# A change to a kernel

A Trainium2 kernel in Tile. Each change is traced through the code before it is run; then its result is given, and at the end why.

## The inputs

From the reference program:

~~~python
kernel_name = 'mk_recurrent_d2_jaxref_r8_3aa6dd'
~~~

The reference program's inputs, by name, type and shape:

~~~text
L0_attn_x: float32 [4, 1024, 128]
L0_attn_w_kqv: float32 [128, 384]
L0_ffn_gate_w1: float32 [128, 128]
L0_ffn_gate_b1: float32 [128]
L0_ffn_gate_w2: float32 [8, 128]
L0_ffn_gate_b2: float32 [8]
L0_ffn_W1: float32 [512, 128]
L0_ffn_b1: float32 [512]
L0_ffn_W2: float32 [128, 512]
L0_ffn_b2: float32 [128]
L0_ffn_TW1: float32 [8, 512, 128]
L0_ffn_Tb1: float32 [8, 512]
L0_ffn_TW2: float32 [8, 128, 512]
L0_ffn_Tb2: float32 [8, 128]
L1_attn_Wq: float32 [128, 128]
L1_attn_bq: float32 [128]
L1_attn_Wk: float32 [128, 128]
L1_attn_bk: float32 [128]
L1_attn_Wv: float32 [128, 128]
L1_attn_bv: float32 [128]
L1_attn_Wo: float32 [128, 128]
L1_attn_bo: float32 [128]
L1_attn_rel_bias_table: float32 [32, 16]
L1_attn_grep_W: float32 [8, 8]
L1_attn_grep_b: float32 [8]
L1_attn_grep_a: float32 [1, 16, 1, 1]
L1_ffn_w1_w: float32 [512, 128]
L1_ffn_w1_s: float32 [512]
L1_ffn_w2_w: float32 [512, 128]
L1_ffn_w2_s: float32 [512]
L1_ffn_h1_w: float32 [512, 512]
L1_ffn_h1_s: float32 [512]
L1_ffn_h2_w: float32 [512, 512]
L1_ffn_h2_s: float32 [512]
L1_ffn_w3_w: float32 [128, 512]
L1_ffn_w3_s: float32 [128]
~~~

## The kernel

This version passes the check below.

~~~python
import math
from contextlib import ExitStack
import numpy as np
import concourse.bass as bass
import concourse.tile as tile
from concourse import mybir
from concourse._compat import with_exitstack
F32 = mybir.dt.float32
AF = mybir.ActivationFunctionType
ALU = mybir.AluOpType
AX = mybir.AxisListType
PSUM = bass.MemoryType.PSUM
P = 128
B, S, D = 4, 1024, 128
H, HD = 16, 8
W = 64
F = 512
FC = F // P
E = 8
U = 512
L = 128
NEG = -1.0e30
LIMIT = 60.0
C_ID, C_MP, C_SEL, C_EXP, C_TOT, C_TOF = np.cumsum([0, 128, 4, 64, 256, 128]).tolist()
C_N = C_TOF + 128
VEC = {}
for _name, _n in (
    ("gb1", 1), ("gb2", 8), ("b1", 4), ("b2", 1), ("bq", 1), ("bk", 1), ("bv", 1), ("bo", 1),
    ("gW", 8), ("gb", 8), ("ga", 1), ("pb", 4), ("w1s", 4), ("w2s", 4), ("h1s", 4), ("h2s", 4), ("w3s", 1),
):
    VEC[_name] = (sum(n for _, n in VEC.values()), _n)
V_N = sum(n for _, n in VEC.values())
def constants():
    c = np.zeros((P, C_N), np.float32)
    p = np.arange(P)
    c[:, C_ID:C_ID + P] = np.eye(P)
    g = np.arange(4)
    c[:, C_MP:C_MP + 4] = (p[:, None] % 32) // 8 == g
    r = np.arange(32)
    for half in range(2):
        c[:, C_SEL + 32 * half:C_SEL + 32 * half + 32] = r[None, :] == 16 * half + p[:, None] // 8
        c[:, C_EXP + P * half:C_EXP + P * half + P] = (p[:, None] % 32) == 16 * half + p[None, :] // 8
    tot = np.tile((r[None, :] // 8 == g[:, None]).reshape(1, P), (P, 1))
    c[:, C_TOT:C_TOT + P] = tot
    c[:, C_TOF:C_TOF + P] = tot * (p[:, None] < W)
    x = (2.0 ** 8) ** (1.0 / H)
    slopes = np.array([1.0 / x ** (i + 1) for i in range(H)], np.float32)
    q = np.arange(P)
    key = np.where((p[:, None] >= W) & (q[None, :] < W), p[:, None] - P, p[:, None])
    dist = q[None, :] - key
    seen = (dist >= 0) & (dist <= W)
    bias = np.where(seen[:, None, :], -slopes[None, :, None] * dist[:, None, :].astype(np.float32), np.float32(NEG))
    return c, np.ascontiguousarray(bias.astype(np.float32).reshape(P, H * P))
@with_exitstack
def block_kernel(ctx: ExitStack, tc: tile.TileContext, a: dict, out: bass.AP):
    nc = tc.nc
    PE, DVE, ACT, POOL = nc.tensor, nc.vector, nc.scalar, nc.gpsimd
    const = ctx.enter_context(tc.tile_pool(name="const", bufs=1))
    main = ctx.enter_context(tc.tile_pool(name="main", bufs=1))
    tmp = ctx.enter_context(tc.tile_pool(name="tmp", bufs=2))
    ps = ctx.enter_context(tc.tile_pool(name="ps", bufs=1, space=PSUM))
    def bank(shape=(P, 512)):
        return ps.tile(list(shape), F32, tag="M", name="ps_M", bufs=3)
    def four(shape):
        return ps.tile(list(shape), F32, tag="S", name="ps_S", bufs=1)
    def t2k():
        return tmp.tile([P, 512], F32, tag="t2k", name="t2k", bufs=4)
    def small(shape, tag):
        return tmp.tile(list(shape), F32, tag=tag, name=tag)
    x = main.tile([P, B, S], F32, tag="x", name="x")
    g1 = main.tile([P, B, S], F32, tag="g1", name="g1")
    xt = [g1[:, b, :].rearrange("p (i d) -> p i d", d=P) for b in range(B)]
    cst = const.tile([P, C_N], F32, tag="cst", name="cst")
    vec = const.tile([P, V_N], F32, tag="vec", name="vec")
    wqkv = const.tile([P, 3 * D], F32, tag="wqkv", name="wqkv")
    wg = const.tile([P, D + E], F32, tag="wg", name="wg")
    bias = const.tile([P, 4, 4, P], F32, tag="bias", name="bias")
    w1 = const.tile([P, F], F32, tag="w1", name="w1")
    w2 = const.tile([P, F], F32, tag="w2", name="w2")
    e8 = const.tile([E, 1 + F + D], F32, tag="e8", name="e8")
    wa = const.tile([P, 4 * D], F32, tag="wa", name="wa")
    nba = const.tile([P, 2], F32, tag="nba", name="nba")
    gsel = const.tile([P, 2, 2, 32], F32, tag="gsel", name="gsel")
    ssel = const.tile([P, 2, 32], F32, tag="ssel", name="ssel")
    nc.scalar.dma_start(out=g1[:, 0, 0:U], in_=a["xt"][:, 0:U])
    nc.sync.dma_start(out=wqkv, in_=a["wqkv"])
    nc.sync.dma_start(out=cst, in_=a["const"])
    nc.scalar.dma_start(out=g1[:, 0, U:S], in_=a["xt"][:, U:S])
    nc.sync.dma_start(out=vec, in_=a["vec"])
    nc.sync.dma_start(out=wg, in_=a["wg"])
    nc.scalar.dma_start(out=bias.rearrange("p j g q -> p (j g q)"), in_=a["bias"])
    nc.sync.dma_start(out=e8, in_=a["e8"])
    nc.sync.dma_start(out=w1, in_=a["w1"])
    nc.sync.dma_start(out=w2, in_=a["w2"])
    def v(name, i=0, n=1):
        at = VEC[name][0] + i
        return vec[:, at:at + n]
    ident = cst[:, C_ID:C_ID + P]
    mpart = cst[:, C_MP:C_MP + 4]
    sel = cst[:, C_SEL:C_SEL + 64].rearrange("p (g c) -> p g c", g=2)
    expand = cst[:, C_EXP:C_EXP + 256].rearrange("p (g c) -> p g c", g=2)
    totals = [cst[:, at:at + P].rearrange("p (g c) -> p g c", g=4) for at in (C_TOT, C_TOF)]
    xn = main.tile([P, B, S], F32, tag="xn", name="xn")
    vb = main.tile([P, 24 + 9 * 512], F32, tag="vb", name="vb")
    DVE.memset(vb[:, 0:2328], 0.0)
    POOL.memset(vb[:, 2328:24 + 9 * 512], 0.0)
    slots = vb[:, 24:24 + 9 * 512].rearrange("p (m h q) -> p m h q", m=9, h=H)[:, :, :, 0:HD]
    def tokens(u):
        b, c = u // 2, (u % 2) * U
        return b, slice(c, c + U)
    def ln_stats(src):
        stats = small([P, 4, 6], "stats")
        mv = small([P, 4, 2], "mv")
        for i in range(4):
            DVE.bn_stats(stats[:, i, :], src[:, i, :])
        for i in range(4):
            DVE.bn_aggr(mv[:, i, :], stats[:, i, :])
        rstd = small([P, 4], "rstd")
        POOL.tensor_scalar(rstd, mv[:, :, 1], 1e-5, None, ALU.add)
        POOL.tensor_tensor(rstd, rstd, power, ALU.pow)
        nt = tmp.tile([P, 4, P], F32, tag="nt", name="nt", bufs=2)
        for i in range(4):
            DVE.tensor_scalar(nt[:, i, :], src[:, i, :], mv[:, i, 0:1], rstd[:, i:i + 1], ALU.subtract, ALU.mult)
        return nt
    def ln_in(u):
        return ln_stats(xt[u // 2][:, 4 * (u % 2):4 * (u % 2) + 4, :])
    def ln_mid(u):
        b, cx = tokens(u)
        turned = ps.tile([P, 4, P], F32, tag="O", name="ps_T")
        for i in range(4):
            PE.transpose(turned[:, i, :], x[:, b, cx.start + i * P:cx.start + (i + 1) * P], ident)
        return ln_stats(turned)
    def ln_back(u, nt):
        b, cx = tokens(u)
        back = bank()
        for i in range(4):
            PE.transpose(back[:, i * P:(i + 1) * P], nt[:, i, :], ident)
        ACT.copy(xn[:, b, cx], back)
    power = const.tile([P, 4], F32, tag="power", name="power")
    POOL.memset(power, -0.5)
    sq = tmp.tile([P, 2 * D], F32, tag="t2k", name="sq", bufs=4)
    DVE.tensor_tensor(sq, wqkv[:, 0:2 * D], wqkv[:, 0:2 * D], ALU.mult)
    nrm = small([P, 2 * H], "nrm")
    DVE.tensor_reduce(nrm, sq.rearrange("p (h d) -> p h d", d=HD), AX.X, ALU.add)
    one = small([P, 1], "one")
    POOL.memset(one, 1.0)
    fp = bank()
    PE.matmul(fp[0:1, 0:2 * H], lhsT=one, rhs=nrm, start=True, stop=True)
    fs = small([1, 2 * H], "fs")
    DVE.tensor_copy(fs, fp[0:1, 0:2 * H])
    fh = small([1, H], "fh")
    DVE.tensor_tensor(fh, fs[:, 0:H], fs[:, H:2 * H], ALU.mult)
    fm = small([1, 1], "fm")
    DVE.tensor_reduce(fm, fh, AX.X, ALU.max)
    flag = tmp.tile([1, 1], mybir.dt.int32, tag="flag", name="flag")
    DVE.tensor_scalar(flag, fm, LIMIT * LIMIT / D, None, ALU.is_lt)
    for u in range(2):
        ln_back(u, ln_in(u))
    def program(exact):
        st = ExitStack()
        l1w = st.enter_context(tc.tile_pool(name="l1w", bufs=1))
        ffn = st.enter_context(tc.tile_pool(name="ffn", bufs=1))
        atp = ExitStack()
        at = atp.enter_context(tc.tile_pool(name="at", bufs=1, side="right"))
        twp = ExitStack()
        tw = twp.enter_context(tc.tile_pool(name="tw", bufs=3, side="right"))
        def big(shape=(P, 4, 4, P)):
            return ffn.tile(list(shape), F32, tag="big", name="big", bufs=6)
        mixed = {}
        def stream(b):
            parts = []
            for name in ("tw1", "tw2"):
                for i in range(E // 2):
                    m = tw.tile([P, 2, F], F32, tag="tw", name="tw")
                    nc.sync.dma_start(out=m.rearrange("p e f -> p (e f)"), in_=a[name][:, 2 * i * F:2 * (i + 1) * F])
                    parts.append(m)
            return parts
        def gates_a(b, hs, i):
            hp = bank()
            PE.matmul(hp, lhsT=wg[:, 0:D], rhs=xn[:, b, i * U:(i + 1) * U], start=True, stop=True)
            junk = t2k()
            ACT.activation(junk, hp, AF.Relu, bias=v("gb1"), accum_out=hs[:, i:i + 1])
        def gates_b(hs):
            hsum = small([P, 1], "hsum")
            DVE.tensor_tensor(hsum, hs[:, 0:1], hs[:, 1:2], ALU.add)
            hrep = small([P, P], "hrep")
            DVE.tensor_copy(hrep, hsum.to_broadcast([P, P]))
            gp = bank()
            PE.matmul(gp[:, 0:E], lhsT=hrep, rhs=wg[:, D:D + E], start=True, stop=True)
            gr = small([P, E], "gr")
            DVE.scalar_tensor_tensor(gr, gp[:, 0:E], 1.0 / S, v("gb2", 0, E), ALU.mult, ALU.add)
            gtp = bank()
            PE.matmul(gtp[0:E, 0:1], lhsT=wg[:, D:D + E], rhs=hsum, start=True, stop=True)
            gt = small([E, 1], "gt")
            DVE.scalar_tensor_tensor(gt, gtp[0:E, 0:1], 1.0 / S, e8[:, 0:1], ALU.mult, ALU.add)
            return gr, gt
        def gates_c(b, h):
            gr, gt = h
            bp = bank()
            for c in range(FC + 1):
                PE.matmul(bp[:, c:c + 1], lhsT=e8[:, 1 + c * P:1 + (c + 1) * P], rhs=gt, start=True, stop=True)
            mb = at.tile([P, FC + 1], F32, tag="mb", name="mb", bufs=2)
            DVE.tensor_tensor(mb, bp[:, 0:FC + 1], v("b1", 0, FC + 1), ALU.add)
            own = [at.tile([P, F], F32, tag=f"mw{j}", name=f"mw{j}", bufs=2) for j in range(2)]
            mixed[b] = (own[0], own[1], mb)
        def mix(b, h, parts):
            gr, _ = h
            for m, base, more in ((mixed[b][0], w1, parts[0:4]), (mixed[b][1], w2, parts[4:8])):
                for e in range(E):
                    DVE.scalar_tensor_tensor(m, more[e // 2][:, e % 2, :], gr[:, e:e + 1], base if e == 0 else m, ALU.mult, ALU.add)
                    yield
        def mix_first(h, parts):
            gr, _ = h
            diag = big((P, E, P))
            POOL.tensor_tensor(
                diag,
                ident.unsqueeze(1).to_broadcast([P, E, P]),
                gr.unsqueeze(2).to_broadcast([P, E, P]),
                ALU.mult,
            )
            for m, base, more in ((mixed[0][0], w1, parts[0:4]), (mixed[0][1], w2, parts[4:8])):
                mp = bank()
                PE.matmul(mp, lhsT=ident, rhs=base, start=True, stop=False)
                for e in range(E):
                    PE.matmul(mp, lhsT=diag[:, e, :], rhs=more[e // 2][:, e % 2, :], start=False, stop=(e == E - 1))
                    if e == 3:
                        yield
                ACT.copy(m, mp)
                yield
        keys = {"k": at.tile([P, W + U], F32, tag="k", name="k")}
        def qkv(u):
            b, cx = tokens(u)
            mp = four((P, 4, U))
            qp, kp, vp = mp[:, 0, :], mp[:, 1, :], mp[:, 2, :].rearrange("p (t d) -> p t d", t=4)
            PE.matmul(qp, lhsT=wqkv[:, D:2 * D], rhs=xn[:, b, cx], start=True, stop=True)
            qm = at.tile([P, 4, U], F32, tag="qm", name="qm")
            for g in range(4):
                ACT.activation(qm[:, g, :], qp, AF.Copy, scale=mpart[:, g:g + 1])
            PE.matmul(kp, lhsT=wqkv[:, 0:D], rhs=xn[:, b, cx], start=True, stop=True)
            k = keys["k"]
            if u % 2 == 0:
                POOL.memset(k[:, 0:W], 0.0)
                POOL.memset(slots[W:P, 0], 0.0)
            else:
                POOL.tensor_copy(k[:, 0:W], k[:, U:U + W])
                POOL.tensor_copy(slots[W:P, 0], slots[W:P, 8])
            DVE.tensor_scalar(k[:, W:W + U], kp, 1.0 / math.sqrt(D), None, ALU.mult)
            for t in range(4):
                PE.matmul(vp[:, t, :], lhsT=xn[:, b, cx.start + t * P:cx.start + (t + 1) * P], rhs=wqkv[:, 2 * D:3 * D], start=True, stop=True)
            src = vp.rearrange("p t (h d) -> p t h d", h=H)
            for rows, first in ((slice(0, W), 0), (slice(0, W), 1), (slice(W, P), 1), (slice(W, P), 2)):
                ACT.copy(slots[rows, first:first + 7:2], src[rows])
            keys["q"] = qm
        def scores(u, t):
            k, qm = keys["k"], keys["q"]
            sp = four((P, 4, 4, P))
            def mm(j, rows, key, q0, n):
                r = slice(32 * j, 32 * j + 32)
                PE.matmul(
                    sp[rows, j, :, q0:q0 + n],
                    lhsT=k[r, key:key + W],
                    rhs=qm[r, :, t * P + q0:t * P + q0 + n],
                    start=True,
                    stop=True,
                )
            for j in range(4):
                mm(j, slice(0, W), W + t * P, 0, P)
                mm(j, slice(W, P), t * P, 0, W)
            for j in range(4):
                mm(j, slice(W, P), P + t * P, W, W)
            pr = big()
            DVE.tensor_tensor(pr, sp, bias, ALU.add)
            if exact:
                if u % 2 == 0 and t == 0:
                    POOL.memset(pr[W:P, :, :, 0:W], NEG)
                for j in range(4):
                    tp = bank((P, 4, P))
                    for g in range(4):
                        PE.transpose(tp[:, g, :], pr[:, j, g, :], ident)
                    mx = small([P, 4], "mx")
                    DVE.tensor_reduce(mx, tp, AX.X, ALU.max)
                    less = t2k().rearrange("p (g k) -> p g k", g=4)
                    DVE.tensor_tensor(less, tp, mx.unsqueeze(2).to_broadcast([P, 4, P]), ALU.subtract)
                    tb = bank((P, 4, P))
                    for g in range(4):
                        PE.transpose(tb[:, g, :], less[:, g, :], ident)
                    DVE.tensor_copy(pr[:, j, :, :], tb)
            ACT.activation(pr, pr, AF.Exp)
            return pr
        def weighted(u, t, pr, s):
            op = ps.tile([P, 2, P], F32, tag="O", name="ps_O")
            for i in range(2):
                qs = slice(W * i, W * i + W)
                at0 = 24 + 512 * (2 * t + i)
                for g in range(4):
                    for j in range(4):
                        PE.matmul(
                            op[32 * j:32 * j + 32, 0, qs],
                            lhsT=vb[:, at0 + 128 * j + 24 * g:at0 + 128 * j + 24 * g + 32],
                            rhs=pr[:, j, g, qs],
                            start=(g == 0),
                            stop=(g == 3),
                        )
            spans = ((slice(0, P), 0),)
            if u % 2 == 0 and t == 0:
                spans = ((slice(0, W), 1), (slice(W, P), 0))
            for qs, first in spans:
                for g in range(4):
                    for j in range(4):
                        PE.matmul(
                            op[32 * j:32 * j + 32, 1, qs],
                            lhsT=totals[first][:, g, :],
                            rhs=pr[:, j, g, qs],
                            start=(g == 0),
                            stop=(g == 3),
                        )
            inv = small([P, P], "inv")
            DVE.reciprocal(inv, op[:, 1, :])
            DVE.tensor_tensor(s[:, t * P:(t + 1) * P], op[:, 0, :], inv, ALU.mult)
        def hid0(u):
            b, cx = tokens(u)
            m1, _, mb = mixed[b]
            hid = big((P, FC, U))
            for c in range(FC):
                hp = bank()
                PE.matmul(hp, lhsT=m1[:, c * P:(c + 1) * P], rhs=xn[:, b, cx], start=True, stop=True)
                ACT.activation(hid[:, c, :], hp, AF.Gelu_apprx_tanh, bias=mb[:, c:c + 1])
            return hid
        def out0(u, hid):
            b, _ = tokens(u)
            _, m2, mb = mixed[b]
            op = bank()
            for c in range(FC):
                PE.matmul(op, lhsT=m2[:, c * P:(c + 1) * P], rhs=hid[:, c, :], start=(c == 0), stop=(c == FC - 1))
            g = t2k()
            ACT.activation(g, op, AF.Silu, bias=mb[:, FC:FC + 1])
            return g
        def residual(u, g, s):
            b, cx = tokens(u)
            POOL.tensor_tensor(g, g, s, ALU.mult)
            POOL.tensor_tensor(x[:, b, cx], x[:, b, cx], g, ALU.add)
        wt = {}
        for name, shape in (("w1", [P, F]), ("w2", [P, F]), ("h1", [P, FC, F]), ("h2", [P, FC, F]), ("w3", [P, FC, D])):
            wt[name] = l1w.tile(shape, F32, tag=f"l1{name}", name=f"l1{name}")
        def load_l1():
            for name, w in wt.items():
                flat = w if len(w.shape) == 2 else w.rearrange("p c f -> p (c f)")
                nc.sync.dma_start(out=flat, in_=a["l1" + name])
        def gated(u):
            b, cx = tokens(u)
            hid = big((P, FC, U))
            for c in range(FC):
                p1, p2 = bank(), bank()
                PE.matmul(p1, lhsT=wt["w1"][:, c * P:(c + 1) * P], rhs=xn[:, b, cx], start=True, stop=True)
                PE.matmul(p2, lhsT=wt["w2"][:, c * P:(c + 1) * P], rhs=xn[:, b, cx], start=True, stop=True)
                sl = t2k()
                ACT.activation(sl, p1, AF.Silu, scale=v("w1s", c))
                DVE.scalar_tensor_tensor(hid[:, c, :], p2, v("w2s", c), sl, ALU.mult, ALU.mult)
                yield hid
        def hidden(name, hid):
            new = big((P, FC, U))
            for c in range(FC):
                hp = bank()
                for i in range(FC):
                    PE.matmul(hp, lhsT=wt[name][:, i, c * P:(c + 1) * P], rhs=hid[:, i, :], start=(i == 0), stop=(i == FC - 1))
                ACT.activation(new[:, c, :], hp, AF.Gelu, scale=v(name + "s", c))
                yield new
        def out1(u, hid):
            b, cx = tokens(u)
            op = bank()
            for i in range(FC):
                PE.matmul(op, lhsT=wt["w3"][:, i, :], rhs=hid[:, i, :], start=(i == 0), stop=(i == FC - 1))
            ACT.activation(g1[:, b, cx], op, AF.Silu, scale=v("w3s"))
        def every(steps):
            for r in steps:
                pass
            return r
        def attend(sl, pool):
            cx = slice(sl * L, (sl + 1) * L)
            hl = L // 2
            q, k, vv = (pool.tile([P, B, L], F32, tag=f"a{m}", name=f"a{m}", bufs=n) for m, n in zip("qkv", (1, 1, 2)))
            for i, (m, bm) in enumerate(((q, "bq"), (k, "bk"), (vv, "bv"))):
                mp = bank((P, B, L))
                for t in range(B):
                    PE.matmul(mp[:, t, :], lhsT=wa[:, i * D:(i + 1) * D], rhs=xn[:, t, cx], start=True, stop=True)
                if i == 1:
                    DVE.tensor_scalar(m, mp, v(bm), None, ALU.add)
                else:
                    ACT.activation(m, mp, AF.Identity, bias=v(bm))
            pd = big((P, B, B, L))
            for s in range(B):
                eng = DVE if s % 2 == 0 else POOL
                eng.tensor_tensor(pd[:, s], q, k[:, s, :].unsqueeze(1).to_broadcast([P, B, L]), ALU.mult)
            yield
            gp = bank((P, 2, hl))
            for gi in range(2):
                for half in range(2):
                    for t in range(B):
                        PE.matmul(
                            gp[32 * t:32 * t + 32, gi, :],
                            lhsT=gsel[:, gi, half, :],
                            rhs=q[:, t, half * hl:(half + 1) * hl],
                            start=(half == 0),
                            stop=(half == 1),
                        )
            gate = pool.tile([P, 2, hl], F32, tag="gate", name="gate")
            for gi in range(2):
                ACT.activation(gate[:, gi, :], gp[:, gi, :], AF.Exp, scale=-1.0, bias=nba[:, gi:gi + 1])
            DVE.tensor_scalar(gate, gate, 1.0, None, ALU.add)
            DVE.reciprocal(gate, gate)
            ga = pool.tile([P, hl], F32, tag="ga", name="ga")
            DVE.tensor_scalar(ga, gate[:, 1, :], v("ga"), -1.0, ALU.mult, ALU.add)
            DVE.tensor_tensor(ga, ga, gate[:, 0, :], ALU.mult)
            DVE.tensor_scalar(ga, ga, 2.0, None, ALU.add)
            gb = pool.tile([P, B, hl], F32, tag="gb", name="gb")
            POOL.tensor_tensor(
                gb,
                ga.unsqueeze(1).to_broadcast([P, B, hl]),
                v("pb", 0, B).unsqueeze(2).to_broadcast([P, B, hl]),
                ALU.mult,
            )
            yield
            sp = bank((P, B, hl))
            for s in range(B):
                for half in range(2):
                    for t in range(B):
                        PE.matmul(
                            sp[32 * t:32 * t + 32, s, :],
                            lhsT=ssel[:, half, :],
                            rhs=pd[:, s, t, half * hl:(half + 1) * hl],
                            start=(half == 0),
                            stop=(half == 1),
                        )
            pr = pool.tile([P, B, hl], F32, tag="apr", name="apr")
            m2 = pool.tile([P, 2, hl], F32, tag="m2", name="m2")
            m1 = pool.tile([P, hl], F32, tag="m1", name="m1")
            DVE.tensor_tensor(pr, sp, gb, ALU.add)
            DVE.tensor_tensor(m2, pr[:, 0:2, :], pr[:, 2:4, :], ALU.max)
            DVE.tensor_tensor(m1, m2[:, 0, :], m2[:, 1, :], ALU.max)
            DVE.tensor_tensor(pr, pr, m1.unsqueeze(1).to_broadcast([P, B, hl]), ALU.subtract)
            ACT.activation(pr, pr, AF.Exp)
            DVE.tensor_tensor(m2, pr[:, 0:2, :], pr[:, 2:4, :], ALU.add)
            DVE.tensor_tensor(m1, m2[:, 0, :], m2[:, 1, :], ALU.add)
            DVE.reciprocal(m1, m1)
            DVE.tensor_tensor(pr, pr, m1.unsqueeze(1).to_broadcast([P, B, hl]), ALU.mult)
            yield
            ep = four((P, B, B, L))
            for s in range(B):
                for half in range(2):
                    for t in range(B):
                        rows = slice(32 * t, 32 * t + 32)
                        PE.matmul(
                            ep[:, t, s, half * hl:(half + 1) * hl],
                            lhsT=expand[rows, half, :],
                            rhs=pr[rows, s, :],
                            start=True,
                            stop=True,
                        )
            pv = big((P, B, B, L))
            DVE.tensor_tensor(pv, ep, vv.unsqueeze(1).to_broadcast([P, B, B, L]), ALU.mult)
            POOL.tensor_tensor(pv[:, :, 0:2, :], pv[:, :, 0:2, :], pv[:, :, 2:4, :], ALU.add)
            acc = xn[:, :, cx]
            POOL.tensor_tensor(acc, pv[:, :, 0, :], pv[:, :, 1, :], ALU.add)
            yield
            op = bank((P, B, L))
            PE.matmul(op, lhsT=wa[:, 3 * D:4 * D], rhs=acc, start=True, stop=True)
            y = t2k().rearrange("p (t l) -> p t l", t=B)
            DVE.scalar_tensor_tensor(y, op, v("bo"), g1[:, :, cx], ALU.add, ALU.mult)
            POOL.tensor_tensor(y, y, x[:, :, cx], ALU.add)
            nc.sync.dma_start(out=out.rearrange("p (b s) -> p b s", b=B)[:, :, cx], in_=y)
            yield
        def unit(u, s, fills):
            def fill():
                for step in next(gaps):
                    step()
            gaps = iter(fills)
            pr, fh = None, None
            for c, fh in enumerate(gated(u - 1)):
                if c == 1:
                    fill()
            if s is not None:
                pr = scores(u, 0)
            fill()
            t = 0
            for name in ("h1", "h2"):
                for c, new in enumerate(hidden(name, fh)):
                    if c % 2 and s is not None:
                        weighted(u, t, pr, s)
                        t += 1
                        if t < 4:
                            pr = scores(u, t)
                    fill()
                fh = new
            out1(u - 1, fh)
        parts = stream(0)
        hs = small([P, 2], "hs")
        for i in range(2):
            gates_a(0, hs, i)
        qkv(0)
        h = gates_b(hs)
        gates_c(0, h)
        for b in range(1, B):
            nc.sync.dma_start(out=g1[:, b, :], in_=a["xt"][:, b * S:(b + 1) * S])
        nc.sync.dma_start(out=x.rearrange("p b s -> p (b s)"), in_=a["x"])
        load_l1()
        nc.sync.dma_start(out=wa, in_=a["wa"])
        s = at.tile([P, U], F32, tag="s", name="s")
        mixing = mix_first(h, parts)
        pr = scores(0, 0)
        next(mixing)
        for t in range(4):
            if t < 3:
                new = scores(0, t + 1)
            weighted(0, t, pr, s)
            pr = new
            next(mixing, None)
            if t == 0:
                gw = small([P, 2], "gw")
                DVE.tensor_reduce(gw, v("gW", 0, 8).rearrange("p (g j) -> p g j", g=2), AX.X, ALU.add)
                DVE.tensor_reduce(nba, v("gb", 0, 8).rearrange("p (g j) -> p g j", g=2), AX.X, ALU.add, negate=True)
                for gi in range(2):
                    POOL.tensor_scalar(gsel[:, gi, :, :], sel, gw[:, gi:gi + 1], None, ALU.mult)
                POOL.tensor_scalar(ssel, sel, HD ** -0.5, None, ALU.mult)
                nts = [ln_in(2), ln_in(3)]
            if t == 1:
                ln_back(2, nts[0])
            if t == 2:
                ln_back(3, nts[1])
        hid = hid0(0)
        residual(0, out0(0, hid), s)
        att = []
        for u in range(1, 8):
            b = u // 2
            if u == 7:
                twp.close()
                l1a = atp.enter_context(tc.tile_pool(name="l1a", bufs=1, side="right"))
                att = [attend(sl, l1a) for sl in range(8)]
            s = at.tile([P, U], F32, tag="s", name="s")
            qkv(u)
            nt = ln_mid(u - 1)
            hid = hid0(u)
            g = out0(u, hid)
            ln_back(u - 1, nt)
            if att:
                next(att[0])
            fills = [[] for _ in range(10)]
            state = {}
            if u == 7:
                order = {0: (0,), 1: (0, 1), 2: (1,), 3: (1,), 4: (0, 2), 5: (2,), 6: (1, 2), 7: (3,), 8: (2, 3), 9: (3,)}
                for i, who in order.items():
                    fills[i] = [lambda w=w: next(att[w]) for w in who]
            elif u == 6:
                pass
            elif u % 2 == 0:
                def stats(i, u=u, state=state):
                    state[i] = ln_in(u + 2 + i)
                fills[0] = [lambda: stats(0)]
                fills[2] = [lambda: stats(1)]
                fills[3] = [lambda: ln_back(u + 2, state[0])]
                fills[5] = [lambda: ln_back(u + 3, state[1])]
            else:
                parts = stream(b + 1)
                hs = small([P, 2], "hs")
                def gb_():
                    state["h"] = gates_b(hs)
                def gc_():
                    gates_c(b + 1, state["h"])
                    state["mix"] = mix(b + 1, state["h"], parts)
                def mx(n=3):
                    for _ in range(n):
                        next(state["mix"], None)
                fills[1] = [lambda: gates_a(b + 1, hs, 0)]
                fills[2] = [lambda: gates_a(b + 1, hs, 1)]
                fills[3] = [gb_]
                fills[4] = [gc_, mx]
                for i in range(5, 10):
                    fills[i] = [mx]
            unit(u, s, fills)
            residual(u, g, s)
        nt = ln_mid(7)
        for i in (3, 0, 1, 2):
            next(att[i])
        ln_back(7, nt)
        next(att[3])
        next(att[4])
        order = {0: (4, 5), 1: (4, 5), 2: (5,), 3: (4, 6), 4: (5, 6), 5: (6, 7), 6: (7, 7), 7: (), 8: (6,), 9: (7,)}
        unit(8, None, [[lambda w=w: next(att[w]) for w in order[i]] for i in range(10)])
        for i in range(4, 8):
            next(att[i])
        atp.close()
        st.close()
    fast = nc.values_load(flag[0:1, 0:1], min_val=0, max_val=1)
    with tc.If(fast > 0) as branch:
        with tc.manual_schedule(engines={mybir.EngineType.PE, mybir.EngineType.Activation}):
            program(False)
    with branch.Else():
        with tc.manual_schedule(engines={mybir.EngineType.PE, mybir.EngineType.Activation}):
            program(True)
def kernel(**inputs):
    import concourse.bacc as bacc
    from concourse.bass_utils import run_bass_kernel_spmd
    i = {n: np.asarray(w) for n, w in inputs.items()}
    f0 = {n[7:]: w for n, w in i.items() if n.startswith("L0_ffn_")}
    a1 = {n[8:]: w for n, w in i.items() if n.startswith("L1_attn_")}
    f1 = {n[7:]: w for n, w in i.items() if n.startswith("L1_ffn_")}
    def cols(w, n):
        return w.reshape(n, P).T
    def chunks(w):
        return w.reshape(-1, P, w.shape[-1]).transpose(1, 0, 2).reshape(P, -1)
    def rows(w):
        return np.broadcast_to(w.reshape(1, -1), (P, w.size))
    t = np.arange(4)
    bucket = np.abs(t[None, :] - t[:, None]) + 16 * (t[None, :] > t[:, None])
    pb = a1["rel_bias_table"][bucket]
    pb = np.broadcast_to(pb.transpose(0, 2, 1)[:, None], (4, 2, H, 4)).reshape(P, 4)
    vec = {
        "gb1": cols(f0["gate_b1"], 1), "gb2": rows(f0["gate_b2"]), "b1": cols(f0["b1"], 4), "b2": cols(f0["b2"], 1),
        "bq": cols(a1["bq"], 1), "bk": cols(a1["bk"], 1), "bv": cols(a1["bv"], 1), "bo": cols(a1["bo"], 1),
        "gW": np.tile(a1["grep_W"].T, (H, 1)), "gb": rows(a1["grep_b"]),
        "ga": np.tile(a1["grep_a"].reshape(H, 1), (8, 1)), "pb": pb,
        "w1s": cols(f1["w1_s"], 4), "w2s": cols(f1["w2_s"], 4), "h1s": cols(f1["h1_s"], 4), "h2s": cols(f1["h2_s"], 4),
        "w3s": cols(f1["w3_s"], 1),
    }
    const, bias = constants()
    arrays = {
        "x": i["L0_attn_x"].reshape(B * S, D).T,
        "xt": i["L0_attn_x"].reshape(-1, P, D).transpose(1, 0, 2).reshape(P, B * S),
        "const": const,
        "bias": bias,
        "vec": np.concatenate([vec[n] for n in VEC], axis=1),
        "wqkv": i["L0_attn_w_kqv"],
        "wg": np.concatenate([f0["gate_w1"].T, f0["gate_w2"].T], axis=1),
        "w1": f0["W1"].T,
        "w2": chunks(f0["W2"].T),
        "tw1": f0["TW1"].transpose(2, 0, 1).reshape(P, E * F),
        "tw2": f0["TW2"].transpose(2, 0, 1).reshape(FC, P, E, D).transpose(1, 2, 0, 3).reshape(P, E * F),
        "e8": np.concatenate([f0["gate_b2"].reshape(E, 1), f0["Tb1"], f0["Tb2"]], axis=1),
        "wa": np.concatenate([a1[n].T for n in ("Wq", "Wk", "Wv", "Wo")], axis=1),
        "l1w1": f1["w1_w"].T,
        "l1w2": f1["w2_w"].T,
        "l1h1": chunks(f1["h1_w"].T),
        "l1h2": chunks(f1["h2_w"].T),
        "l1w3": chunks(f1["w3_w"].T),
    }
    nc = bacc.Bacc("TRN2", target_bir_lowering=False, num_devices=1)
    feed, aps = {}, {}
    for name, w in arrays.items():
        w = np.ascontiguousarray(w)
        feed[f"in_{name}"] = w
        aps[name] = nc.dram_tensor(f"in_{name}", w.shape, mybir.dt.from_np(w.dtype), kind="ExternalInput").ap()
    out = nc.dram_tensor("out", (P, B * S), F32, kind="ExternalOutput").ap()
    with tile.TileContext(nc) as tc:
        block_kernel(tc, aps, out)
    r = run_bass_kernel_spmd(nc, [feed], core_ids=[0])
    return np.ascontiguousarray(r.results[0]["out"].T.reshape(B, S, D))
~~~

## The check

Each version is built for the chip and then run in the instruction-level simulator with its race detector on. The run must end, and the outputs must be finite and agree with the reference within bounds. A version can fail by a data race, a semaphore race, a deadlock, NaN or inf, wrong values, a read of memory that it has not written, or a refusal by the build. The simulator fills memory that was never written with NaN and refuses most reads of bytes that still belong to an earlier tile. Tile gives a tile its slot at its first write; tiles of one tag take their slots in the order in which the code first writes them, while other ready work may be reordered; a deadlock over slots is found when the kernel is built.

## Change 1, to the kernel above

~~~diff
--- before.py
+++ after.py
@@ -80,6 +80,7 @@
     e8 = const.tile([E, 1 + F + D], F32, tag="e8", name="e8")
     wa = const.tile([P, 4 * D], F32, tag="wa", name="wa")
     nba = const.tile([P, 2], F32, tag="nba", name="nba")
+    qga = const.tile([P, 2], F32, tag="qga", name="qga")
     gsel = const.tile([P, 2, 2, 32], F32, tag="gsel", name="gsel")
     ssel = const.tile([P, 2, 32], F32, tag="ssel", name="ssel")
     nc.scalar.dma_start(out=g1[:, 0, 0:U], in_=a["xt"][:, 0:U])
@@ -218,25 +219,25 @@
                 gr.unsqueeze(2).to_broadcast([P, E, P]),
                 ALU.mult,
             )
-            for m, base, more in ((mixed[0][0], w1, parts[0:4]), (mixed[0][1], w2, parts[4:8])):
-                mp = bank()
-                PE.matmul(mp, lhsT=ident, rhs=base, start=True, stop=False)
-                for e in range(E):
-                    PE.matmul(mp, lhsT=diag[:, e, :], rhs=more[e // 2][:, e % 2, :], start=False, stop=(e == E - 1))
-                    if e == 3:
-                        yield
-                ACT.copy(m, mp)
+            m1, m2, _ = mixed[0]
+            mp = bank()
+            PE.matmul(mp, lhsT=ident, rhs=w1, start=True, stop=False)
+            for e in range(E):
+                PE.matmul(mp, lhsT=diag[:, e, :], rhs=parts[e // 2][:, e % 2, :], start=False, stop=(e == E - 1))
+            ACT.copy(m1, mp)
+            for e in range(E):
                 yield
+                DVE.scalar_tensor_tensor(m2, parts[4 + e // 2][:, e % 2, :], gr[:, e:e + 1], w2 if e == 0 else m2, ALU.mult, ALU.add)
+            yield
         keys = {"k": at.tile([P, W + U], F32, tag="k", name="k")}
         def qkv(u):
             b, cx = tokens(u)
             mp = four((P, 4, U))
             qp, kp, vp = mp[:, 0, :], mp[:, 1, :], mp[:, 2, :].rearrange("p (t d) -> p t d", t=4)
             PE.matmul(qp, lhsT=wqkv[:, D:2 * D], rhs=xn[:, b, cx], start=True, stop=True)
-            qm = at.tile([P, 4, U], F32, tag="qm", name="qm")
-            for g in range(4):
-                ACT.activation(qm[:, g, :], qp, AF.Copy, scale=mpart[:, g:g + 1])
             PE.matmul(kp, lhsT=wqkv[:, 0:D], rhs=xn[:, b, cx], start=True, stop=True)
+            for t in range(4):
+                PE.matmul(vp[:, t, :], lhsT=xn[:, b, cx.start + t * P:cx.start + (t + 1) * P], rhs=wqkv[:, 2 * D:3 * D], start=True, stop=True)
             k = keys["k"]
             if u % 2 == 0:
                 POOL.memset(k[:, 0:W], 0.0)
@@ -244,9 +245,10 @@
             else:
                 POOL.tensor_copy(k[:, 0:W], k[:, U:U + W])
                 POOL.tensor_copy(slots[W:P, 0], slots[W:P, 8])
+            qm = at.tile([P, 4, U], F32, tag="qm", name="qm")
+            for g in range(4):
+                ACT.activation(qm[:, g, :], qp, AF.Copy, scale=mpart[:, g:g + 1])
             DVE.tensor_scalar(k[:, W:W + U], kp, 1.0 / math.sqrt(D), None, ALU.mult)
-            for t in range(4):
-                PE.matmul(vp[:, t, :], lhsT=xn[:, b, cx.start + t * P:cx.start + (t + 1) * P], rhs=wqkv[:, 2 * D:3 * D], start=True, stop=True)
             src = vp.rearrange("p t (h d) -> p t h d", h=H)
             for rows, first in ((slice(0, W), 0), (slice(0, W), 1), (slice(W, P), 1), (slice(W, P), 2)):
                 ACT.copy(slots[rows, first:first + 7:2], src[rows])
@@ -326,12 +328,14 @@
                 PE.matmul(hp, lhsT=m1[:, c * P:(c + 1) * P], rhs=xn[:, b, cx], start=True, stop=True)
                 ACT.activation(hid[:, c, :], hp, AF.Gelu_apprx_tanh, bias=mb[:, c:c + 1])
             return hid
-        def out0(u, hid):
+        def out0(u, hid, between=None):
             b, _ = tokens(u)
             _, m2, mb = mixed[b]
             op = bank()
             for c in range(FC):
                 PE.matmul(op, lhsT=m2[:, c * P:(c + 1) * P], rhs=hid[:, c, :], start=(c == 0), stop=(c == FC - 1))
+                if c == 1 and between is not None:
+                    between()
             g = t2k()
             ACT.activation(g, op, AF.Silu, bias=mb[:, FC:FC + 1])
             return g
@@ -405,14 +409,12 @@
                         )
             gate = pool.tile([P, 2, hl], F32, tag="gate", name="gate")
             for gi in range(2):
-                ACT.activation(gate[:, gi, :], gp[:, gi, :], AF.Exp, scale=-1.0, bias=nba[:, gi:gi + 1])
-            DVE.tensor_scalar(gate, gate, 1.0, None, ALU.add)
-            DVE.reciprocal(gate, gate)
+                ACT.activation(gate[:, gi, :], gp[:, gi, :], AF.Tanh, scale=0.5, bias=nba[:, gi:gi + 1])
             ga = pool.tile([P, hl], F32, tag="ga", name="ga")
-            DVE.tensor_scalar(ga, gate[:, 1, :], v("ga"), -1.0, ALU.mult, ALU.add)
-            DVE.tensor_tensor(ga, ga, gate[:, 0, :], ALU.mult)
-            DVE.tensor_scalar(ga, ga, 2.0, None, ALU.add)
-            gb = pool.tile([P, B, hl], F32, tag="gb", name="gb")
+            DVE.tensor_scalar(ga, gate[:, 1, :], qga[:, 0:1], qga[:, 1:2], ALU.mult, ALU.add)
+            DVE.scalar_tensor_tensor(ga, gate[:, 0, :], 1.0, ga, ALU.add, ALU.mult)
+            POOL.tensor_scalar(ga, ga, 2.0, None, ALU.add)
+            gb = pool.tile([P, B, hl], F32, tag="gb", name="gb", bufs=2)
             POOL.tensor_tensor(
                 gb,
                 ga.unsqueeze(1).to_broadcast([P, B, hl]),
@@ -431,7 +433,7 @@
                             start=(half == 0),
                             stop=(half == 1),
                         )
-            pr = pool.tile([P, B, hl], F32, tag="apr", name="apr")
+            pr = pool.tile([P, B, hl], F32, tag="apr", name="apr", bufs=2)
             m2 = pool.tile([P, 2, hl], F32, tag="m2", name="m2")
             m1 = pool.tile([P, hl], F32, tag="m1", name="m1")
             DVE.tensor_tensor(pr, sp, gb, ALU.add)
@@ -505,29 +507,35 @@
         load_l1()
         nc.sync.dma_start(out=wa, in_=a["wa"])
         s = at.tile([P, U], F32, tag="s", name="s")
+        pr = scores(0, 0)
         mixing = mix_first(h, parts)
-        pr = scores(0, 0)
         next(mixing)
-        for t in range(4):
-            if t < 3:
-                new = scores(0, t + 1)
-            weighted(0, t, pr, s)
-            pr = new
-            next(mixing, None)
-            if t == 0:
-                gw = small([P, 2], "gw")
-                DVE.tensor_reduce(gw, v("gW", 0, 8).rearrange("p (g j) -> p g j", g=2), AX.X, ALU.add)
-                DVE.tensor_reduce(nba, v("gb", 0, 8).rearrange("p (g j) -> p g j", g=2), AX.X, ALU.add, negate=True)
-                for gi in range(2):
-                    POOL.tensor_scalar(gsel[:, gi, :, :], sel, gw[:, gi:gi + 1], None, ALU.mult)
-                POOL.tensor_scalar(ssel, sel, HD ** -0.5, None, ALU.mult)
-                nts = [ln_in(2), ln_in(3)]
-            if t == 1:
-                ln_back(2, nts[0])
-            if t == 2:
-                ln_back(3, nts[1])
+        new = scores(0, 1)
+        weighted(0, 0, pr, s)
+        for _ in range(4):
+            next(mixing)
+        nts = [ln_in(2), ln_in(3)]
+        pr, new = new, scores(0, 2)
+        weighted(0, 1, pr, s)
+        for _ in range(4):
+            next(mixing)
+        ln_back(2, nts[0])
+        pr, new = new, scores(0, 3)
+        weighted(0, 2, pr, s)
         hid = hid0(0)
-        residual(0, out0(0, hid), s)
+        weighted(0, 3, new, s)
+        g = out0(0, hid)
+        residual(0, g, s)
+        ln_back(3, nts[1])
+        gw = small([P, 2], "gw")
+        DVE.tensor_reduce(gw, v("gW", 0, 8).rearrange("p (g j) -> p g j", g=2), AX.X, ALU.add)
+        DVE.tensor_reduce(nba, v("gb", 0, 8).rearrange("p (g j) -> p g j", g=2), AX.X, ALU.add)
+        DVE.tensor_scalar(nba, nba, 0.5, None, ALU.mult)
+        DVE.tensor_scalar(qga[:, 0:1], v("ga"), 0.25, None, ALU.mult)
+        DVE.tensor_scalar(qga[:, 1:2], v("ga"), 0.25, -0.5, ALU.mult, ALU.add)
+        for gi in range(2):
+            POOL.tensor_scalar(gsel[:, gi, :, :], sel, gw[:, gi:gi + 1], None, ALU.mult)
+        POOL.tensor_scalar(ssel, sel, HD ** -0.5, None, ALU.mult)
         att = []
         for u in range(1, 8):
             b = u // 2
@@ -539,14 +547,13 @@
             qkv(u)
             nt = ln_mid(u - 1)
             hid = hid0(u)
-            g = out0(u, hid)
-            ln_back(u - 1, nt)
+            g = out0(u, hid, lambda: ln_back(u - 1, nt))
             if att:
                 next(att[0])
             fills = [[] for _ in range(10)]
             state = {}
             if u == 7:
-                order = {0: (0,), 1: (0, 1), 2: (1,), 3: (1,), 4: (0, 2), 5: (2,), 6: (1, 2), 7: (3,), 8: (2, 3), 9: (3,)}
+                order = {0: (0,), 1: (0, 1), 2: (1,), 3: (1,), 4: (0,), 5: (2,), 6: (1, 2), 7: (2, 3), 8: (3,), 9: (3,)}
                 for i, who in order.items():
                     fills[i] = [lambda w=w: next(att[w]) for w in who]
             elif u == 6:
@@ -578,12 +585,12 @@
             unit(u, s, fills)
             residual(u, g, s)
         nt = ln_mid(7)
-        for i in (3, 0, 1, 2):
+        for i in (0, 1, 2, 3, 2):
             next(att[i])
         ln_back(7, nt)
         next(att[3])
         next(att[4])
-        order = {0: (4, 5), 1: (4, 5), 2: (5,), 3: (4, 6), 4: (5, 6), 5: (6, 7), 6: (7, 7), 7: (), 8: (6,), 9: (7,)}
+        order = {0: (4, 5), 1: (4, 5), 2: (5,), 3: (4,), 4: (6,), 5: (5, 6), 6: (6, 7), 7: (7, 7), 8: (6,), 9: (7,)}
         unit(8, None, [[lambda w=w: next(att[w]) for w in order[i]] for i in range(10)])
         for i in range(4, 8):
             next(att[i])
~~~

### Trace

1. Hunks in order.
 - New const tile `qga`, [P,2], 8 B.
 - `mix_first`: m1 is still built in PSUM; m2 becomes a DVE chain over `parts[4..7]`.
 - `qkv`: the `vp` matmuls move before the `qm` copies (tags S and qm).
 - `out0` gains a `between` call after c=1 (tag M).
 - `attend`: the gate uses Tanh, `qga` and `nba`; `gb` and `apr` get bufs=2.
 - Prologue: scores, mixing, weighted and `hid0(0)` are reordered; `gw`, `nba`, `gsel` and `ssel` move later.
 - u loop: `ln_back` runs inside `out0`.
 - `order` tables and the `att` sequence after the loop are changed.

2. `mix_first` counts. The first `next` runs the diag, 9 matmuls and `ACT.copy(m1, mp)`, then stops at the yield of e=0. The next 4 run e=0..3 and stop before e=4. The last 4 run e=4..7 and stop at the final yield. That is 1+4+4 calls for 9 yields, so no StopIteration occurs. m2 is seeded from `w2` at e=0 and complete after e=7, before `out0(0, hid)`. `more[e // 2][:, e % 2, :]` became `parts[4 + e // 2]`, the same tiles. `gr` is an SBUF [P,1] scalar, legal on DVE.

3. Can the tw slots lock? There are 8 tiles over 3 slots. Part 3 needs part 0's slot, freed by PE matmuls e=0,1. Part 7 needs part 4's slot, freed by DVE e=0,1. `ln_in(2)` needs `g1[:,1]`, loaded after part 7. DVE steps e=0..3 are written before `ln_in(2)`, so even strict order frees part 4 first. PE meets `ln_back(2, nts[0])` only later. No cycle.

4. Score rotation. pr=s0, new=s1, weighted 0 uses s0. Then pr=s1, new=s2, weighted 1 uses s1. Then pr=s2, new=s3, weighted 2 uses s2, and `weighted(0, 3, new, s)` uses s3. Live big tiles at `hid0(0)` are s3, hid and perhaps s2, against 6 slots. `nt` has 2 slots: nts[0] and nts[1]. The next one, `ln_mid(0)`, is written after `ln_back(3, nts[1])`. The bookkeeping agrees.

5. `qkv`. qp, kp and vp sit in banks 0, 1 and 2 of one S tile. Four vp matmuls share a bank with start=True each, but each group is one matmul, and cleared bits leave data intact as the Trainium skill's PSUM page states. `qm` (one slot) is first written by ACT after the previous scores in PE order. `slots[W:P, 8]` is still copied before `ACT.copy` overwrites it. Nothing new is read unwritten.

6. Does `between` upset `op`'s accumulation? `op` holds one M bank with c=0,1 added. `ln_back` takes another through `back = bank()`, and its transposes clear bits only in that bank. Two of three banks are in use; hid0's banks are freed by Gelu copies written earlier. xn of unit u-1 is overwritten, while `hid0(u)` reads unit u's half. The lambda runs at once with the current u and nt.

7. Gate algebra. The old value is (a·σ1 − 1)·σ0 + 2. With σ=(1+T)/2 it becomes (a/4·T1 + a/4 − 1/2)(1+T0) + 2. `qga[:,0]`=a/4 and `qga[:,1]`=a/4−0.5. `nba` is now +sum times 0.5, matching scale=0.5. The STT computes (T0+1)·ga. The values agree. `qga` and `nba` are written after `residual(0, g, s)`, with first reads in `attend` at u=7. The POOL add of 2.0 touches SBUF only.

8. `attend` has 5 yields.
 - u=7: att0 gets s1 before the fills, then s2 at f0, s3 at f1, s4 at f4. att1 gets s1–s3 at f1, f2, f3 and s4 at f6. att2 gets s1–s3 at f5, f6, f7. att3 gets s1–s3 at f7, f8, f9.
 - After: (0,1,2,3,2) gives s5, s5, s4, s4, s5; then att3 s5 and att4 s1.
 - Unit 8: att4 s2, s3, s4 at f0, f1, f3. att5 s1–s4 at f0, f1, f2, f5. att6 s1–s4 at f4, f5, f6, f8. att7 s1 at f6, s2 and s3 at f7, s4 at f9. The last loop runs s5.
 Every generator gets exactly five.

9. Slots under that order.
 - aq, ak (1 each): every s1 follows the previous slice's s2; at f0 of unit 8, 4's s2 precedes 5's s1.
 - av (2), s1 to s4: pairs (0,1), (1,2), (2,3), (4,5), (5,6), (6,7); att2 enters at f5 after att0's s4 at f4, att6 at f4 after att4's s4 at f3. Two at most.
 - apr (2), s3 to s4: pairs (0,1), (2,3), (4,5), (6,7); att2 at f7 follows att1's s4 at f6. Two at most.
 - big (6), u=7 f6: the two hidden tiles, pr, pd2 and pv1 make 5.
 No slot is wanted before its release is written.

10. Data order. Stage 4 writes `xn[:, :, cx]`; gated(6) has ended before f1, and s4 comes at f4 earliest. In unit 8, s4 of att4 is at f3, after gated(7). Stage 5 of slices 0–3 reads g1 after `out1(6)`, since it follows unit(7); slices 4–7 follow unit(8). att4's s1 follows `ln_back(7, nt)`. Tile adds the waits.

11. Space. l1a now takes aq 2048, ak 2048, av 4096, gate 512, ga 256, gb 2048, apr 2048, m2 512, m1 256 = 13824 B, above tw's 12288 B. Raw totals:
 - const: 2832+224+1536+544+8192+2048+2048+2564+2048+8+8+512+256+16 = 22836.
 - main: 3·16384+18528 = 67680.
 - tmp: 8192 (t2k) + 4096 (nt) + 1024 (hrep) + 1024 (inv) + 1096 (the rest) = 15432.
 - l1w 22528; big 49152.
 - at: 40+8192+2304+8192+2048 = 20776.
 The sum with l1a is 212228. Rounding each tile to 32 B adds 108 (const), 440 (tmp) and 24 (mb): 212800. The limit, 224 KiB less 16 KiB, is about 208 KiB. It fits with little to spare; any further builder reservation is not printed.

12. Forecast. No race, cycle or wrong value appears. The riskiest new access is DVE's m2 chain, closed by the eight `next(mixing)` calls before `out0(0, hid)`. The remaining risk is the narrow margin, which would be a build refusal. A pass is expected.

Verdict before the run: it passes the check (chance of passing: 79 in 100).

### Result

The version passed the check. It also gave the right result on a Trainium2 chip.

## Why change 1 passed

A near version was refused by the build:

~~~text
ValueError: I-303: Engine Pool is invalid for TensorScalarPtr instruction. Must be DVE. A scalar_tensor_tensor runs only on the Vector engine (DVE), and the compiler refuses the program. Use nc.vector.scalar_tensor_tensor
  line 653, in kernel: block_kernel(tc, aps, out)
  line 595, in block_kernel: program(False)
  line 509, in program: mix_first(h, parts)
  line 229, in mix_first: POOL.scalar_tensor_tensor(m2, parts[4 + e // 2][:, e % 2, :], gr[:, e:e + 1], w2 if e == 0 else m2, ALU.mult, ALU.add)
~~~

From that version to this one:

~~~diff
--- before.py
+++ after.py
@@ -227,5 +227,7 @@
             ACT.copy(m1, mp)
             for e in range(E):
-                POOL.scalar_tensor_tensor(m2, parts[4 + e // 2][:, e % 2, :], gr[:, e:e + 1], w2 if e == 0 else m2, ALU.mult, ALU.add)
+                yield
+                DVE.scalar_tensor_tensor(m2, parts[4 + e // 2][:, e % 2, :], gr[:, e:e + 1], w2 if e == 0 else m2, ALU.mult, ALU.add)
+            yield
         keys = {"k": at.tile([P, W + U], F32, tag="k", name="k")}
         def qkv(u):
@@ -413,5 +415,5 @@
             DVE.scalar_tensor_tensor(ga, gate[:, 0, :], 1.0, ga, ALU.add, ALU.mult)
             POOL.tensor_scalar(ga, ga, 2.0, None, ALU.add)
-            gb = pool.tile([P, B, hl], F32, tag="gb", name="gb")
+            gb = pool.tile([P, B, hl], F32, tag="gb", name="gb", bufs=2)
             POOL.tensor_tensor(
                 gb,
@@ -432,5 +434,5 @@
                             stop=(half == 1),
                         )
-            pr = pool.tile([P, B, hl], F32, tag="apr", name="apr")
+            pr = pool.tile([P, B, hl], F32, tag="apr", name="apr", bufs=2)
             m2 = pool.tile([P, 2, hl], F32, tag="m2", name="m2")
             m1 = pool.tile([P, hl], F32, tag="m1", name="m1")
@@ -507,10 +509,15 @@
         s = at.tile([P, U], F32, tag="s", name="s")
         pr = scores(0, 0)
-        mix_first(h, parts)
+        mixing = mix_first(h, parts)
+        next(mixing)
         new = scores(0, 1)
         weighted(0, 0, pr, s)
+        for _ in range(4):
+            next(mixing)
         nts = [ln_in(2), ln_in(3)]
         pr, new = new, scores(0, 2)
         weighted(0, 1, pr, s)
+        for _ in range(4):
+            next(mixing)
         ln_back(2, nts[0])
         pr, new = new, scores(0, 3)
~~~

The easiest place to break is the new m2 chain in `mix_first`. Its operation is `scalar_tensor_tensor`, and the message states the rule: it "runs only on the Vector engine (DVE)". The near version wrote `POOL.scalar_tensor_tensor(m2, ...)`, and the build refused exactly that line (I-303, called from `mix_first`). This version writes `DVE.scalar_tensor_tensor(m2, ...)` with the same operands. The other fused operations of the change, such as `DVE.scalar_tensor_tensor(ga, ...)`, are on DVE too. What moved to Pool, `POOL.tensor_scalar(ga, ga, 2.0, None, ALU.add)`, is a different instruction that stands in both versions.

The move added `yield`s, so a plain call `mix_first(h, parts)` would only create a generator. `mixing = mix_first(h, parts)`, one `next(mixing)` and two loops of four give nine calls for nine yields. All eight DVE steps are therefore written before `out0(0, hid)` reads m2. That is read from the code; a version without the calls was not run.

The second buffers of `gb` and `apr` fit, since the build accepted the pools.

The trace in hindsight. The forecast was right. Step 2 decided it: it placed the chain on DVE, where the message says it must be, and counted 1+4+4 calls for nine yields. The recount gives the same five stages per slice in step 8, 13824 B for l1a, and 212800 B in all against about 208 KiB, a narrow margin. Step 11 rested partly on the builder's reservation, which is not printed; the accepted build settles that doubt. Step 9 did not trace `gb`, whose live span is stages 2 to 3; it never needs more than two slots. The gate algebra of step 7 is borne out by the passing comparison.

To carry over. When a multiply-add chain is moved to another engine, check that the engine may run that exact instruction: here `scalar_tensor_tensor` only on DVE. If the move turns the helper into a generator, count its `next` calls against its yields before the first read of the result.
